# A change to a kernel

A Trainium2 kernel in raw Bass. Each change is traced through the code before it is run; then its result is given, and at the end why.

## The inputs

From the reference program:

~~~python
kernel_name = 'mk_macaron_d1_jaxref_r4_a49bb4'
_drawn_inputs = setup_inputs
def setup_inputs(seed: int=0):
    np.random.seed(seed)
    _w = jnp.asarray
    def _L0_attn_setup():
        import jax, jax.numpy as jnp
        import numpy as np
        B, T, D, H = (4, 512, 256, 16)
        HD = D // H
        EPS = 1e-05
        NEG = 10000000000.0
        key = jax.random.key(seed)
        k1, k2, k3 = jax.random.split(key, 3)
        return {'target': jax.random.normal(k1, (B, T, D), dtype=jnp.float32), 'w_qkv': jax.random.normal(k2, (D, 3 * D), dtype=jnp.float32) * 0.02, 'w_proj': jax.random.normal(k3, (D, D), dtype=jnp.float32) * (0.02 / np.sqrt(24.0)), 'b_proj': jnp.zeros((D,), dtype=jnp.float32), 'ln_gamma': jnp.ones((D,), dtype=jnp.float32), 'ln_beta': jnp.zeros((D,), dtype=jnp.float32)}
    _L0_attn_in = _L0_attn_setup()
    def _L0_ffn_setup():
        import jax, jax.numpy as jnp
        import numpy as np
        B, T, D_IN, D_OUT = (4, 512, 256, 256)
        N_EXPERTS, N_ACTIVE = (8, 2)
        key = jax.random.key(seed)
        k1, k2, k3, k4, k5 = jax.random.split(key, 5)
        s_in = 1.0 / np.sqrt(D_IN)
        x = jax.random.normal(k1, (B, T, D_IN), dtype=jnp.float32)
        w_router = jax.random.uniform(k2, (N_EXPERTS, D_IN), jnp.float32, -s_in, s_in)
        b_router = jax.random.uniform(k3, (N_EXPERTS,), jnp.float32, -s_in, s_in)
        w_experts = jax.random.uniform(k4, (N_EXPERTS, D_OUT, D_IN), jnp.float32, -s_in, s_in)
        b_experts = jax.random.uniform(k5, (N_EXPERTS, D_OUT), jnp.float32, -s_in, s_in)
        return {'x': x, 'w_router': w_router, 'b_router': b_router, 'w_experts': w_experts, 'b_experts': b_experts}
    _L0_ffn_in = _L0_ffn_setup()
    _d = {'L0_attn_target': _L0_attn_in['target'], 'L0_attn_w_qkv': _L0_attn_in['w_qkv'], 'L0_attn_w_proj': _L0_attn_in['w_proj'], 'L0_attn_b_proj': _L0_attn_in['b_proj'], 'L0_attn_ln_gamma': _L0_attn_in['ln_gamma'], 'L0_attn_ln_beta': _L0_attn_in['ln_beta'], 'L0_ffn_w_router': _L0_ffn_in['w_router'], 'L0_ffn_b_router': _L0_ffn_in['b_router'], 'L0_ffn_w_experts': _L0_ffn_in['w_experts'], 'L0_ffn_b_experts': _L0_ffn_in['b_experts']}
    _x0 = _d['L0_attn_target']
    _d['L0_attn_target'] = jax.random.normal(jax.random.fold_in(jax.random.key(seed), 1), (4, 1024, 256), dtype=_x0.dtype)
    del _x0
    return _d
def setup_inputs(seed=0):
    import zlib
    import numpy as np
    out = dict(_drawn_inputs(seed))
    spreads = {'L0_attn_b_proj': (0.0, 0.1),
     'L0_attn_ln_gamma': (1.0, 0.2),
     'L0_attn_ln_beta': (0.0, 0.1)}
    factors = {'L0_attn_w_qkv': 8.0, 'L0_attn_w_proj': 8.0}
    for name, (base, spread) in spreads.items():
        noise = np.random.default_rng([zlib.crc32(name.encode()), seed]).standard_normal(out[name].shape)
        drawn = base * np.exp(spread * noise) if base else spread * noise
        out[name] = jnp.asarray(drawn.astype(out[name].dtype))
    for name, factor in factors.items():
        out[name] = (out[name] * factor).astype(out[name].dtype)
    return out
~~~

## The kernel

This version passes the check below. Parts that the changes do not touch are left out, as marked.

~~~python
from contextlib import ExitStack
import concourse.bass as bass
import numpy as np
from concourse import mybir
F32 = mybir.dt.float32
F32R = mybir.dt.float32r
BF16 = mybir.dt.bfloat16
ALU = mybir.AluOpType
ACT = mybir.ActivationFunctionType
AX = mybir.AxisListType
ds = bass.ds
P = 128
BATCH, SEQ, D = 4, 1024, 256
TOK = BATCH * SEQ
NT = TOK // P
DK = D // P
NE = 8
HEADS, HD = 16, 16
CH = 512
TPC = CH // P
NCH = TOK // CH
EPS = 1e-5
GH = 4
HGS = HEADS // GH
NG = BATCH * HGS
KT = SEQ // P
SLOT = 32
SCALE = HD ** -0.5
MASKED = -1.0e30
ROWS = 6 * HD
MROWS = ROWS + 3
PARTS = ((0, 3), (3, 2), (5, 1))
EPIECES = NE * D // CH
WBANKS = 1 + EPIECES * DK
FIRST = (12, 22, 33, 36)
CREDIT = 8
def at(events):
    return max(events, 0) + CREDIT if isinstance(events, int) else events + CREDIT
class Group:
    def __init__(self, turn, u):
        self.turn, self.u = turn, u
        self.n = 3 * turn + u
    def __add__(self, k):
        return Group(self.turn + (self.u + k) // 3, (self.u + k) % 3)
# ... lines 45 to 48 left out
def build(nc, x, w_qkv, w_proj, b_proj, ln_gamma, ln_beta, w_router, b_router, w_experts, b_experts, out):
# ... lines 50 to 52 left out
    s.q_parts = nc.dram_tensor("q_parts", (3, D, TOK), BF16).ap()
    s.k_parts = nc.dram_tensor("k_parts", (3, D, TOK), BF16).ap()
    s.att_num = nc.dram_tensor("att_num", (D, TOK), F32).ap()
    s.att_rec = nc.dram_tensor("att_rec", (HEADS, TOK), F32).ap()
# ... lines 57 to 63 left out
    with ExitStack() as ctx:
        def sb(name, shape, dt=F32, scope=ctx):
            return scope.enter_context(nc.sbuf_tensor(name, shape, dt))
# ... lines 67 to 76 left out
        s.before = sb("before", [P, TPC * NE, NE])
# ... lines 78 to 83 left out
        s.banks = [ctx.enter_context(nc.psum_tensor(f"bank{n}", [P, CH], F32)) for n in range(8)]
# ... lines 85 to 89 left out
            def _(sp):
                front.sync(sp)
                for one in back.every:
                    sp.sem_inc(one, CREDIT)
                back.sync(sp)
            @block.gpsimd
            def _(pool):
                front.gpsimd(pool)
                back.gpsimd(pool)
            @block.scalar
            def _(act):
                front.scalar(act)
                back.scalar(act)
            @block.tensor
            def _(pe):
                front.tensor(pe)
                back.tensor(pe)
            @block.vector
            def _(dve):
                front.vector(dve)
                back.vector(dve)
def ffn(nc, s, ctx, a, first):
    tag = "a" if first else "c"
    offset = s.behind_v if first else s.v_at
    def sb(name, shape, dt=F32):
        nonlocal offset
        here, size = offset, int(np.prod(shape[1:])) * (2 if dt == BF16 else 4)
        offset += -(-size // 32) * 32
        return nc.alloc_sbuf_tensor_at(f"{tag}_{name}", shape, dt, offset=here)
    every = []
    def sem(name):
        every.append(ctx.enter_context(nc.semaphore(f"{tag}_{name}")))
        return every[-1]
    q = Signals()
    if first:
        def once(name):
            return ctx.enter_context(nc.semaphore(name))
        q.x_in = [once(f"x_in{n}") for n in range(3)]
        q.experts_in = [once(f"experts_in{n}") for n in range(EPIECES)]
        q.router_in, q.bias_in, q.qk_in, q.v_in = once("router_in"), once("bias_in"), once("qk_in"), once("v_in")
        q.later_in = once("later_in")
        q.consts, q.bias_zero, q.bias_step, q.bias_placed = once("consts"), once("bias_zero"), once("bias_step"), once("bias_placed")
        q.w_turned, q.w_hi, q.w_lo, q.wqk_hi, q.wqk_lo = once("w_turned"), once("w_hi"), once("w_lo"), once("wqk_hi"), once("wqk_lo")
    q.normed_stats, q.normed_aggr, q.std_done = sem("normed_stats"), sem("normed_aggr"), sem("std_done")
    q.rstd_done, q.norm_ready, q.xh_ready = sem("rstd_done"), sem("norm_ready"), sem("xh_ready")
# ... lines 135 to 206 left out
    def slots(engine, slot):
        slot(0, 0, 0)
        with engine.Fori(0, pairs) as i:
            for u in range(1, 3):
                slot(2 * i + u, u % 2, i + u // 2)
        for c in range(1 + 2 * pairs, last_slot + 1):
            slot(c, c % 2, c // 2)
    def takes_first(c, n):
        return first and isinstance(c, int) and c == NCH - 1 and n < FIRST[0] // TPC
    def exists(c):
        return not isinstance(c, int) or 0 <= c < NCH
    def tiles(c):
        return ds(TPC * c, TPC)
    def norm_stats(dve, src, m, st_, mv_, n_st, n_ag):
        for t in range(TPC):
            last = dve.bn_stats(st_[:, t, :], src(t))
        last.then_inc(n_st, 1)
        dve.wait_ge(n_st, at(m + 1))
        dve.sem_inc(q.apart, 1)
        for t in range(TPC):
            last = dve.bn_aggr(mv_[:, t, :], st_[:, t, :])
        last.then_inc(n_ag, 1)
    def norm_scale(dve, m, mv_, std_, out_ln, n_sd, n_rc, n_rd):
        dve.wait_ge(n_sd, at(m + 1))
        dve.reciprocal(out_ln[:, :, 0:1], std_[:]).then_inc(n_rc, 1)
        dve.wait_ge(n_rc, at(m + 1))
        dve.scalar_tensor_tensor(out=out_ln[:, :, 1:2], in0=mv_[:, :, 0:1], scalar=-1.0, in1=out_ln[:, :, 0:1],
                                 op0=ALU.mult, op1=ALU.mult).then_inc(n_rd, 1)
    def std_of(act, m, mv_, std_, n_ag, n_sd):
        act.wait_ge(n_ag, at(m + 1))
        act.activation(std_[:], mv_[:, :, 1:2], ACT.Sqrt, bias=s.eps[:, 0:1]).then_inc(n_sd, 1)
    def normalize(act, dst, src, ln_, done):
        for t in range(TPC):
            last = act.activation(dst[:, t, :], src(t), ACT.Identity, scale=ln_(t, 0), bias=ln_(t, 1))
        last.then_inc(done, 1)
    def row(c, t):
        return ds(TPC * c + t, 1)
    def xs_tile(m):
        return lambda t: s.xs[:, row(m, t), :].rearrange("p a d -> p (a d)")
    def ln2_of(m):
        return lambda t, n: s.ln2[:, row(m, t), n:n + 1].rearrange("p a b -> p (a b)")
    def transpose_chunk(dst, src):
        for h in range(DK):
            for t in range(TPC):
                last = nc.tensor.transpose(dst[h][:, t * P:(t + 1) * P], src[:, t, h * P:(h + 1) * P], s.ident[:])
        return last
    def pair_product(out_, w, wcols, xv, xcols, x_moves):
        steps = [(a, b, h) for h in range(DK) for a, b in ((0, 0), (0, 1), (1, 0))]
        for n, (a, b, h) in enumerate(steps):
            wa, xa_ = w[a][:, h, wcols], xv[b][:, h, xcols]
            last = nc.tensor.matmul(out_, wa if x_moves else xa_, xa_ if x_moves else wa,
                                    start=(n == 0), stop=(n == len(steps) - 1))
        return last
    def ring_wait(pe, c, i):
        if i >= 4:
            pe.wait_ge(q.combined, at(32 * c + 2 * (i - 3) if exists(c) else 32 * NCH))
            if not exists(c):
                pe.wait_ge(q.qk_rest, at(4 * (c - 2) + (i - 16) + 1))
        else:
            pe.wait_ge(q.combined, at(32 * (c - 1) + 2 * (13 + i)))
            if first:
                pe.wait_ge(q.qk_rest, at(4 * (c - 2) + i + 1))
    def sync(sp):
        if first:
            def load_x(n, lo, hi):
                sp.dma_start(s.xs[:, lo * TPC:hi * TPC, :], s.x_in[:, lo * TPC:hi * TPC, :]).then_inc(q.x_in[n], 16)
# ... lines 273 to 291 left out
        def load_attention(m, par):
            cols = ds(CH * m, CH)
            sp.wait_ge(q.att_ready, at(m - 1))
            loaded = (q.num_loaded0, q.num_loaded1)[par]
            sp.dma_start(num[par][:], s.att_num[:, cols].rearrange("(k p) n -> p k n", p=P)).then_inc(loaded, 16)
            for h in range(DK):
                rows = s.att_rec[h * KT:(h + 1) * KT, cols].unsqueeze(1).broadcast_to([KT, HD, CH])
                sp.dma_start(rec[par][:, h, :], rows).then_inc(loaded, 16)
        def store_parts(m):
            for j in range(4):
                dst = (s.q_parts, s.k_parts)[j // 2]
                sp.wait_ge(q.qk_lo, at(4 * m + j + 1))
                sp.dma_start(dst[:, (j % 2) * P:(j % 2 + 1) * P, ds(CH * m, CH)].rearrange("a p n -> p a n"),
                             part[j][:]).then_inc(q.stored[j], 16)
        def slot(c, par, nth):
            if first:
                if isinstance(c, int) and c == NCH:
                    sp.wait_ge(q.ffn_bank, at(16 * NCH))
                    a.load(sp, Group(0, 1))
                if isinstance(c, int) and c == NCH - 2:
                    for j in range(4):
                        sp.wait_ge(q.stored[j], at(16 * (SEQ // CH)))
# ... lines 314 to 322 left out
            def lead(early, block):
                if (early, block) == (1, 0):
                    sp.wait_ge(a.v_copied, at(NG))
                    for u in range(3):
                        sp.wait_ge(a.stored[u], at(16 * GH * HGS))
                        sp.wait_ge(a.rec_stored[u], at(16 * GH * HGS))
                    load_attention(0, 0)
                    load_attention(1, 1)
                if (early, block) == (0, -1):
                    load_attention(2, 0)
# ... lines 333 to 338 left out
    def gpsimd(pool):
# ... lines 340 to 350 left out
        def clear_masks():
            for par in range(2):
                pool.memset(mask[par][:], 0.0).then_inc(q.mask_zero, 1)
        def add_tiles(c, which):
            for t in which:
                pool.wait_ge(q.combined, at(8 * (TPC * c + t) + 8))
                pool.sem_inc(q.apart, 1)
                pool.tensor_tensor(s.xs[:, row(c, t), :].rearrange("p a d -> p (a d)"), acc[t % 2][0][:],
                                   acc[t % 2][1][:], ALU.add).then_inc(q.x_ready, 1)
        def low_parts(m):
            for j in range(4):
                pool.wait_ge(q.qk_mid, at(4 * m + j + 1))
                pool.tensor_tensor(part[j][:, 2, :], rest[j % 2][:], part[j][:, 1, :],
                                   ALU.subtract).then_inc(q.qk_lo, 1)
        def add_bias(m):
            pool.wait_ge(q.resid_ready, at(m + 1))
            pool.wait_ge(q.xa_ready, at(2 * m))
            wide = s.bproj[:].unsqueeze(1).broadcast_to([P, TPC, D])
            pool.tensor_tensor(residb[:], resid[:], wide, ALU.add).then_inc(q.resid_bias, 1)
        def shift_x(m):
            pool.wait_ge(q.x2_ready, at(m))
            pool.sem_inc(q.apart, 1)
            pool.tensor_tensor(xb[:], s.xs[:, tiles(m), :], s.beta[:].unsqueeze(1).broadcast_to([P, TPC, D]),
                               ALU.add).then_inc(q.x_shifted, 1)
        def affine_add(m):
            pool.wait_ge(q.y_ready, at(m + 1))
            pool.tensor_tensor(yg[:], yn[:], s.gamma[:].unsqueeze(1).broadcast_to([P, TPC, D]),
                               ALU.mult).then_inc(q.scaled, 1)
            pool.wait_ge(q.scaled, at(m + 1))
            pool.wait_ge(q.x_shifted, at(m + 1))
            pool.sem_inc(q.apart, 1)
            pool.tensor_tensor(s.xs[:, tiles(m), :], yg[:], xb[:], ALU.add).then_inc(q.x2_ready, 1)
        def slot(c, par, nth):
            if first:
                if exists(c):
                    add_tiles(c, range(TPC))
                if exists(c - 1):
                    low_parts(c - 1)
                if isinstance(c, int) and c == NCH - 2:
                    a.ready_group0(pool)
            else:
# ... lines 392 to 401 left out
            def lead(early, block):
                if (early, block) == (0, 2):
                    clear_masks()
                if (early, block) == (1, 4):
                    pool.wait_ge(a.expd, at(a.nexp * (NG - 2)))
                    shift_x(0)
                if (early, block) == (1, 6):
                    add_bias(0)
                if (early, block) == (0, 3):
                    add_bias(1)
                if (early, block) == (0, 4):
                    shift_x(1)
# ... lines 414 to 416 left out
        slots(pool, slot)
        if first:
            pool.wait_ge(q.qk_bank, at(4 * NCH))
    def scalar(act):
        def weights_hi(banks):
            for k in banks:
                act.wait_ge(q.w_turned, k + 1)
                if k == 0:
                    src, dst = ring[0][:, 0:DK * NE], s.wr[0][:].rearrange("p k e -> p (k e)")
                else:
                    n, half = divmod(k - 1, DK)
                    src, dst = ring[k % 4][:], s.we[0][:, half, n * CH:(n + 1) * CH]
                act.activation(dst, src, ACT.Copy).then_inc(q.w_hi, 1)
        def split_hi(m, par):
            act.wait_ge(q.turned, at(m + 1))
            act.wait_ge(q.ffn_bank, at(16 * (m - 1)))
            for h in range(DK):
                act.activation(xt[par][0][:, h, :], pt[h][:], ACT.Copy).then_inc(q.hi_ready, 1)
        def logits_out(m):
            act.wait_ge(q.router_done, at(m + 1))
            act.wait_ge(q.logits_turned, at(m))
            act.activation(logits_t[:], pr[0:NE, :], ACT.Identity, bias=s.brouter[:, 0:1]).then_inc(q.logits_ready, 1)
        def mask_out(m, par):
            act.wait_ge(q.mask_turned, at(m + 1))
            act.wait_ge(q.bias_done, at(2 * (m - 1)))
            act.activation(mask_t[par][:], pr_b[:], ACT.Copy).then_inc(q.maskt_ready, 1)
        def bias_out(c, pair):
            act.wait_ge(q.bias_done, at(2 * c + pair + 1))
            act.wait_ge(q.combined, at(8 * (TPC * (c - 1) + 2 * pair + 2)))
            act.activation(ybias[pair][:].rearrange("p t d -> p (t d)"), pb[:], ACT.Copy).then_inc(q.bias_ready, 1)
        def spread(m):
            std_of(act, m, mv, std, q.normed_aggr, q.std_done)
        def norm(m):
            act.wait_ge(q.norm_ready, at(m + 1))
            act.wait_ge(q.turned, at(m))
            act.sem_inc(q.apart, 1)
            normalize(act, xh, xs_tile(m), lambda t, n: ln[:, t, n:n + 1], q.xh_ready)
        def norm2(m):
            std_of(act, m, mv2, std2, q.aggr2, q.std2)
            act.wait_ge(q.norm2, at(m + 1))
            act.wait_ge(q.turned2, at(m))
            act.sem_inc(q.apart, 1)
            normalize(act, xh2, xs_tile(m), ln2_of(m), q.xh2_ready)
        def split2(m):
            act.wait_ge(q.turned2, at(m + 1))
            act.wait_ge(q.v_bank, at(2 * m))
            act.wait_ge(q.qk_bank, at(4 * m))
            act.wait_ge(q.lo2_ready, at(m))
            for h in range(DK):
                act.activation(xt2[:, h, :], pt[h][:], ACT.Copy)
                last = act.activation(xt2r[0][:, h, :], pt[h][:], ACT.Copy)
            last.then_inc(q.hi2_ready, 1)
        def v_out(m):
            for pair in range(2):
                act.wait_ge(q.v_bank, at(2 * m + pair + 1))
                act.sem_inc(q.apart, 1)
                act.activation(s.v_all[:, ds(TPC * m + 2 * pair, 2), :], pt[pair][:].rearrange("p (t d) -> p t d", d=D),
                               ACT.Copy).then_inc(q.v_ready, 1)
        def qk_hi(m, j):
            act.wait_ge(q.qk_bank, at(4 * m + j + 1))
            act.wait_ge(q.stored[j], at(16 * m))
            act.activation(part[j][:, 0, :], ring[j][:], ACT.Copy).then_inc(q.qk_hi, 1)
        def qk_mid(m, j):
            act.wait_ge(q.qk_rest, at(4 * m + j + 1))
            act.activation(part[j][:, 1, :], rest[j % 2][:], ACT.Copy).then_inc(q.qk_mid, 1)
        def residual(m):
            act.wait_ge(q.resid_bias, at(m))
            act.sem_inc(q.apart, 1)
            normalize(act, resid, xs_tile(m), ln2_of(m), q.resid_ready)
        def norm3(m):
            std_of(act, m, mv3, std3, q.aggr3, q.std3)
            act.wait_ge(q.norm3, at(m + 1))
            act.wait_ge(q.scaled, at(m))
            normalize(act, yn, lambda t: xa[:, t, :], lambda t, n: ln3[:, t, n:n + 1], q.y_ready)
        def slot(c, par, nth):
            if exists(c):
                bias_out(c, 0)
            if first and exists(c - 1):
                norm2(c - 1)
            if not first and exists(c + 2):
                norm3(c + 2)
            if exists(c + 1):
                split_hi(c + 1, 1 - par)
                logits_out(c + 1)
            if exists(c):
                bias_out(c, 1)
            if first and exists(c - 1):
                split2(c - 1)
                v_out(c - 1)
            if not first and exists(c + 3):
                residual(c + 3)
            if exists(c + 2):
                spread(c + 2)
            if exists(c + 1):
                mask_out(c + 1, 1 - par)
            if exists(c + 2):
                norm(c + 2)
            if first and exists(c - 1):
                for j in (0, 2):
                    qk_hi(c - 1, j)
                    qk_hi(c - 1, j + 1)
                    qk_mid(c - 1, j)
                    qk_mid(c - 1, j + 1)
        if first:
            act.dma_start(wr_in[:], s.w_router).then_inc(q.router_in, 16)
            act.dma_start(be_in[:], s.b_experts).then_inc(q.bias_in, 16)
            act.dma_start(s.brouter[:], s.b_router).then_inc(q.router_in, 16)
            act.dma_start(wqk_in, s.w_qk).then_inc(q.qk_in, 16)
            act.dma_start(s.wv[:], s.w_v).then_inc(q.v_in, 16)
            act.wait_ge(q.consts, 3)
            act.activation(unused[:], s.eps[:, 0:1], ACT.Sqrt)
            weights_hi((0,))
            spread(0)
            norm(0)
            weights_hi(range(1, 5))
            split_hi(0, 0)
            weights_hi(range(5, WBANKS))
            act.wait_ge(q.router_in, 2 * 16)
            act.sem_inc(q.apart, 1)
            logits_out(0)
            act.wait_ge(q.qk_in, 16)
            act.activation(s.wqk[0][:], wqk_in, ACT.Copy).then_inc(q.wqk_hi, 1)
            mask_out(0, 0)
            spread(1)
            norm(1)
        else:
            def lead(early, block):
                if (early, block) == (1, 5):
                    act.wait_ge(a.v_copied, at(NG))
                    residual(0)
                if (early, block) == (0, 2):
                    residual(1)
                if (early, block) == (0, 1):
                    std_of(act, 0, mv3, std3, q.aggr3, q.std3)
                if (early, block) == (0, 5):
                    std_of(act, 0, mv, std, q.normed_aggr, q.std_done)
                    std_of(act, 1, mv3, std3, q.aggr3, q.std3)
                if (early, block) == (0, 7):
                    split_hi(0, 0)
                if (early, block) == (0, 8):
                    logits_out(0)
            a.scalar(act, lead)
            mask_out(0, 0)
            spread(1)
            norm(1)
        slots(act, slot)
        if first:
            for j in range(4):
                act.wait_ge(q.stored[j], at(16 * NCH))
    def tensor(pe):
        def turn(m):
            pe.wait_ge(q.xh_ready, at(m + 1))
            if first:
                pe.wait_ge(q.v_ready, at(2 * (m - 2)))
            elif isinstance(m, int):
                pe.wait_ge(q.xa_ready, at(2 * min(m + 2, NCH)))
            else:
                pe.wait_ge(q.xa_ready, at(2 * (m + 2)))
            pe.wait_ge(q.lo_ready, at(2 * m))
            transpose_chunk(pt, xh).then_inc(q.turned, 1)
        def router(m, par):
            pe.wait_ge(q.lo_ready, at(2 * m + 2))
            pe.wait_ge(q.maskt_ready, at(m))
            pair_product(pr[0:NE, :], s.wr, slice(0, NE), xt[par], slice(0, CH), True).then_inc(q.router_done, 1)
        def turn_logits(m):
            pe.wait_ge(q.logits_ready, at(m + 1))
            pe.sem_inc(q.apart, 1)
            for t in range(TPC):
                last = nc.tensor.transpose(pr[:, t * NE:(t + 1) * NE], logits_t[:, t * P:(t + 1) * P],
                                           s.ident[0:NE, 0:NE])
            last.then_inc(q.logits_turned, 1)
        def turn_mask(m, par):
            pe.wait_ge(q.mask_ready, at(m + 1))
            nc.tensor.transpose(pr_b[:], mask[par][:].rearrange("p t e -> p (t e)"),
                                s.ident_b[:]).then_inc(q.mask_turned, 1)
        def bias(c, par, pair):
            pe.wait_ge(q.maskt_ready, at(c + 1))
            pe.wait_ge(q.bias_ready, at(2 * c + pair))
            for i in range(2):
                last = nc.tensor.matmul(pb[:, i * D:(i + 1) * D], mask_t[par][:], s.bias_rows[:, 2 * pair + i, :],
                                        start=True, stop=True)
            last.then_inc(q.bias_done, 1)
        def experts(c, par, t, which=range(4)):
            for n in which:
                ring_wait(pe, c, 4 * t + n)
                pair_product(ring[n][:], s.we, slice(n * CH, (n + 1) * CH), xt[par], slice(t * P, (t + 1) * P),
                             False).then_inc(q.ffn_bank, 1)
                if (t, n) == (TPC - 1, 2) and exists(c + 1):
                    turn_mask(c + 1, 1 - par)
                if takes_first(c, n):
                    if (t, n) == (0, 0):
                        pe.wait_ge(a.consts, at(2))
                        pe.wait_ge(q.maskt_ready, at(NCH))
                    a.first_scores(pe, FIRST[0] // TPC * t + n, FIRST[0] // TPC * t + n + 1)
        def turn2(m):
            pe.wait_ge(q.xh2_ready, at(m + 1))
            pe.wait_ge(q.lo_ready, at(2 * min(m + 3, NCH) if isinstance(m, int) else 2 * (m + 3)))
            pe.wait_ge(q.v_ready, at(2 * m))
            transpose_chunk(pt, xh2).then_inc(q.turned2, 1)
        def values(m):
            pe.wait_ge(q.hi2_ready, at(m + 1))
            for pair in range(2):
                for i in range(2):
                    for h in range(DK):
                        t = 2 * pair + i
                        last = nc.tensor.matmul(pt[pair][:, i * D:(i + 1) * D], xt2[:, h, t * P:(t + 1) * P],
                                                s.wv[:, h, :], start=(h == 0), stop=(h == DK - 1))
                last.then_inc(q.v_bank, 1)
        def queries_keys(m, c):
            pe.wait_ge(q.lo2_ready, at(m + 1))
            for j in range(4):
                ring_wait(pe, c, 16 + j)
                pair_product(ring[j][:], s.wqk, slice(j * P, (j + 1) * P), xt2r, slice(0, CH),
                             True).then_inc(q.qk_bank, 1)
        def project(m, par, pairs=(0, 1)):
            pe.wait_ge(q.att_ready, at(m + 1))
            pe.wait_ge(q.lo_ready, at(2 * (m - 1) if not isinstance(m, int) or m > 1 else 0))
            pe.wait_ge(q.xa_ready, at(2 * m))
            for pair in pairs:
                for i in range(2):
                    for h in range(DK):
                        t = 2 * pair + i
                        last = nc.tensor.matmul(pt[pair][:, i * D:(i + 1) * D], att[par][:, h, t * P:(t + 1) * P],
                                                s.wp[:, h, :], start=(h == 0), stop=(h == DK - 1))
                last.then_inc(q.proj_bank, 1)
        def slot(c, par, nth):
            if not first and exists(c + 2):
                project(c + 2, par)
            if first and isinstance(c, int) and c == 0:
                experts(0, 0, 0, (0, 1))
                turn_mask(0, 0)
                experts(0, 0, 0, (2,))
                pe.wait_ge(q.bias_placed, 16 * 3 * TPC)
                bias(0, 0, 0)
                experts(0, 0, 0, (3,))
            elif exists(c):
                bias(c, par, 0)
                experts(c, par, 0)
            if exists(c + 1):
                turn(c + 1)
            if exists(c):
                experts(c, par, 1)
            if exists(c + 1):
                router(c + 1, 1 - par)
            if first and not exists(c):
                pe.wait_ge(q.bias_ready, at(2 * NCH))
                pe.wait_ge(q.qk_rest, at(4 * (NCH - 1)))
                a.first_scores(pe, FIRST[0], FIRST[1])
            if first and exists(c - 1):
                turn2(c - 1)
            if first and not exists(c):
                a.first_scores(pe, FIRST[1], FIRST[2])
            if exists(c):
                bias(c, par, 1)
                experts(c, par, 2)
            if exists(c + 1):
                turn_logits(c + 1)
            if first and exists(c - 1):
                values(c - 1)
            if first and not exists(c):
                a.first_scores(pe, FIRST[2], FIRST[3])
                pe.wait_ge(a.mread, at(FIRST[3]))
            if exists(c):
                experts(c, par, 3)
            if first and exists(c - 1):
                queries_keys(c - 1, c)
        def turn_weights(banks):
            for k in banks:
                if k >= 4:
                    pe.wait_ge(q.w_lo, k - 3)
                if k == 0:
                    pe.wait_ge(q.router_in, 2 * 16)
                    for h in range(DK):
                        last = nc.tensor.transpose(ring[0][:, h * NE:(h + 1) * NE], wr_in[:, h * P:(h + 1) * P],
                                                   s.ident[0:NE, 0:NE])
                else:
                    n, half = divmod(k - 1, DK)
                    pe.wait_ge(q.experts_in[n], 16)
                    for i in range(4):
                        last = nc.tensor.transpose(ring[k % 4][:, i * P:(i + 1) * P],
                                                   we_in[:, 4 * n + i, half * P:(half + 1) * P], s.ident[:])
                last.then_inc(q.w_turned, 1)
        if first:
            pe.wait_ge(q.consts, 4)
            turn_weights(range(5))
            turn(0)
            turn_weights(range(5, WBANKS))
            pe.wait_ge(q.w_lo, 1)
            router(0, 0)
            turn_logits(0)
            pe.wait_ge(q.w_lo, WBANKS)
            pe.wait_ge(q.v_in, 16)
            pe.wait_ge(q.wqk_lo, 1)
        else:
            def lead(early, block):
                if (early, block) == (1, 10):
                    pe.wait_ge(a.mread, at(a.max_banks))
                    project(0, 0, (0,))
                if (early, block) == (1, 11):
                    project(0, 0, (1,))
                if (early, block) == (0, 2):
                    project(1, 1, (0,))
                if (early, block) == (0, 3):
                    project(1, 1, (1,))
                if (early, block) == (0, 6):
                    turn(0)
                if (early, block) == (0, 8):
                    router(0, 0)
                if (early, block) == (0, 9):
                    turn_logits(0)
            a.tensor(pe, lead)
            turn_mask(0, 0)
            pe.wait_ge(a.expd, at(a.nexp * NG))
            pe.wait_ge(a.o_copied, at(2 * NG))
        slots(pe, slot)
        if first:
            pe.wait_ge(q.v_ready, at(2 * NCH))
            pe.wait_ge(q.qk_rest, at(4 * NCH))
    def vector(dve):
        def weights_lo(banks):
            for k in banks:
                dve.wait_ge(q.w_hi, k + 1)
                if k == 0:
                    src = ring[0][:, 0:DK * NE]
                    hi, lo = (w[:].rearrange("p k e -> p (k e)") for w in s.wr)
                else:
                    n, half = divmod(k - 1, DK)
                    src = ring[k % 4][:]
                    hi, lo = (w[:, half, n * CH:(n + 1) * CH] for w in s.we)
                dve.tensor_tensor(lo, src, hi.bitcast(F32), ALU.subtract).then_inc(q.w_lo, 1)
        def bias_parts():
            dve.wait_ge(q.bias_in, 16)
            dve.tensor_copy(be_part[:, 0, :], be_in[:]).then_inc(q.bias_step, 1)
            dve.wait_ge(q.bias_step, 1)
            dve.tensor_tensor(be_rest[:], be_in[:], be_part[:, 0, :], ALU.subtract).then_inc(q.bias_step, 1)
            dve.wait_ge(q.bias_step, 2)
            dve.tensor_copy(be_part[:, 1, :], be_rest[:]).then_inc(q.bias_step, 1)
            dve.wait_ge(q.bias_step, 3)
            dve.tensor_tensor(be_part[:, 2, :], be_rest[:], be_part[:, 1, :], ALU.subtract).then_inc(q.bias_step, 1)
        def norm(m):
            if first and isinstance(m, int) and m <= 2:
                dve.wait_ge(q.x_in[m], 16)
                dve.sem_inc(q.apart, 1)
            if not first:
                dve.wait_ge(q.x2_ready, at(m + 1))
                dve.sem_inc(q.apart, 1)
            norm_stats(dve, xs_tile(m), m, st, mv, q.normed_stats, q.normed_aggr)
        def scale(m):
            norm_scale(dve, m, mv, std, ln, q.std_done, q.rstd_done, q.norm_ready)
        def norm2(m):
            dve.wait_ge(q.x_ready, at(TPC * m + TPC))
            dve.sem_inc(q.apart, 1)
            norm_stats(dve, xs_tile(m), m, st2, mv2, q.st2, q.aggr2)
            norm_scale(dve, m, mv2, std2, s.ln2[:, tiles(m), :], q.std2, q.rstd2, q.norm2)
        def split_lo(m, par):
            for h in range(DK):
                dve.wait_ge(q.hi_ready, at(2 * m + h + 1))
                dve.tensor_tensor(xt[par][1][:, h, :], pt[h][:], xt[par][0][:, h, :].bitcast(F32),
                                  ALU.subtract).then_inc(q.lo_ready, 1)
        def split2(m):
            dve.wait_ge(q.hi2_ready, at(m + 1))
            dve.wait_ge(q.qk_bank, at(4 * m))
            dve.tensor_tensor(xt2r[1][:], xt2[:], xt2r[0][:].bitcast(F32), ALU.subtract).then_inc(q.lo2_ready, 1)
        def ranks(m, par):
            dve.wait_ge(q.logits_turned, at(m + 1))
            dve.tensor_copy(logits[:], pr[:, 0:TPC * NE]).then_inc(q.logits_copied, 1)
            dve.wait_ge(q.logits_copied, at(m + 1))
            other = logits[:].rearrange("p (t e) -> p t e", e=NE).unsqueeze(2).broadcast_to([P, TPC, NE, NE])
            own = logits[:].unsqueeze(2).broadcast_to([P, TPC * NE, NE])
            wide = lambda a: a[:].rearrange("p (t e) f -> p t e f", e=NE)
            own4 = own.rearrange("p (t e) f -> p t e f", e=NE)
            dve.tensor_tensor(wide(eq), other, own4, ALU.is_equal).then_inc(q.rank_step, 1)
            dve.tensor_tensor(wide(gt), other, own4, ALU.is_gt).then_inc(q.rank_step, 1)
            dve.wait_ge(q.rank_step, at(5 * m + 1))
            dve.tensor_tensor(wins[:], eq[:], s.before[:], ALU.mult).then_inc(q.rank_step, 1)
            dve.wait_ge(q.rank_step, at(5 * m + 3))
            dve.tensor_tensor(eq[:], wins[:], gt[:], ALU.add).then_inc(q.rank_step, 1)
            dve.wait_ge(q.rank_step, at(5 * m + 4))
            dve.tensor_reduce(rank[:], eq[:], AX.X, ALU.add).then_inc(q.rank_step, 1)
            dve.wait_ge(q.rank_step, at(5 * m + 5))
            dve.wait_ge(q.mask_zero, at(2))
            dve.wait_ge(q.mask_turned, at(m - 1))
            copies = rank[:].rearrange("p (t e) -> p t e", e=NE).unsqueeze(2).broadcast_to([P, TPC, 3, NE])
            dve.tensor_scalar(mask[par][:, :, 0:3 * NE].rearrange("p t (a e) -> p t a e", e=NE), copies,
                              2.0, 0.5, ALU.is_lt, ALU.mult).then_inc(q.mask_ready, 1)
        def combine(c, par, t):
            done = 8 * (TPC * c + t)
            for n in range(4):
                dve.wait_ge(q.ffn_bank, at(16 * c + 4 * t + n + 1))
                if n == 0:
                    dve.wait_ge(q.bias_ready, at(2 * c + t // 2 + 1))
                    dve.wait_ge(q.mask_ready, at(c + 1))
                    dve.wait_ge(q.x_ready, at(TPC * c + t - 1))
                for i in range(2):
                    dst = acc[t % 2][i]
                    if n:
                        dve.wait_ge(q.combined, at(done + 2 * (n - 1) + i + 1))
                        base = dst[:]
                    else:
                        base = (ybias[t // 2][:, t % 2, :], xs_tile(c)(t))[i]
                    dve.scalar_tensor_tensor(out=dst[:], in0=ring[n][:, i * D:(i + 1) * D],
                                             scalar=mask[par][:, t, 2 * n + i:2 * n + i + 1], in1=base,
                                             op0=ALU.mult, op1=ALU.add).then_inc(q.combined, 1)
                if takes_first(c, n):
                    a.first_reads(dve, FIRST[0] // TPC * t + n, FIRST[0] // TPC * t + n + 1)
        def qk_rests(m):
            for j in range(4):
                dve.wait_ge(q.qk_hi, at(4 * m + j + 1))
                dve.wait_ge(q.qk_lo, at(4 * m + j - 1))
                dve.tensor_tensor(rest[j % 2][:], ring[j][:], part[j][:, 0, :], ALU.subtract).then_inc(q.qk_rest, 1)
        def attended(m, par, nth):
            dve.wait_ge((q.num_loaded0, q.num_loaded1)[par], at(16 * 3 * (nth + 1)))
            dve.wait_ge(q.proj_bank, at(2 * (m - 1)))
            dve.tensor_tensor(att[par][:], num[par][:], rec[par][:], ALU.mult).then_inc(q.att_ready, 1)
        def add_residual(m):
            dve.wait_ge(q.resid_bias, at(m + 1))
            dve.wait_ge(q.y_ready, at(m))
            for pair in range(2):
                dve.wait_ge(q.proj_bank, at(2 * m + pair + 1))
                dve.tensor_tensor(xa[:, 2 * pair:2 * pair + 2, :], pt[pair][:].rearrange("p (t d) -> p t d", d=D),
                                  residb[:, 2 * pair:2 * pair + 2, :], ALU.add).then_inc(q.xa_ready, 1)
            dve.wait_ge(q.xa_ready, at(2 * m + 2))
            norm_stats(dve, lambda t: xa[:, t, :], m, st3, mv3, q.st3, q.aggr3)
        def scale3(m):
            norm_scale(dve, m, mv3, std3, ln3, q.std3, q.rstd3, q.norm3)
        def slot(c, par, nth):
            if first and exists(c - 1):
                norm2(c - 1)
            if first and not exists(c):
                a.first_reads(dve, FIRST[0], FIRST[1])
            if not first and exists(c + 2):
                add_residual(c + 2)
                scale3(c + 2)
            if exists(c):
                combine(c, par, 0)
            if exists(c + 1):
                split_lo(c + 1, 1 - par)
            if exists(c):
                combine(c, par, 1)
            if not first and exists(c + 3):
                attended(c + 3, 1 - par, nth + 1 + par)
            if exists(c):
                combine(c, par, 2)
            if exists(c + 1):
                ranks(c + 1, 1 - par)
            if first and exists(c - 1):
                split2(c - 1)
            if first and not exists(c):
                a.first_reads(dve, FIRST[1], FIRST[3])
            if exists(c + 2):
                norm(c + 2)
                scale(c + 2)
            if exists(c):
                combine(c, par, 3)
            if first and exists(c - 1):
                qk_rests(c - 1)
        if first:
            norm(0)
            bias_parts()
            scale(0)
            dve.wait_ge(q.consts, 5)
            dve.sem_inc(q.apart, 1)
            dve.tensor_copy(s.ident_b[:], s.ident[:]).then_inc(q.consts, 1)
            weights_lo(range(5))
            split_lo(0, 0)
            weights_lo(range(5, WBANKS))
            ranks(0, 0)
            dve.wait_ge(q.wqk_hi, 1)
            dve.tensor_tensor(s.wqk[1][:], wqk_in, s.wqk[0][:].bitcast(F32), ALU.subtract).then_inc(q.wqk_lo, 1)
            norm(1)
            scale(1)
        else:
            def scale_tiles(dst, src, ln_, done):
                for t in range(TPC):
                    last = dve.tensor_scalar(dst[:, t, :], src(t), ln_[:, t, 0:1], ln_[:, t, 1:2], ALU.mult, ALU.add)
                last.then_inc(done, 1)
            def sublayer(m):
                dve.wait_ge(q.norm3, at(m + 1))
                dve.wait_ge(q.x2_ready, at(m))
                dve.sem_inc(q.apart, 1)
                scale_tiles(yn, lambda t: xa[:, t, :], ln3, q.y_ready)
                dve.wait_ge(q.y_ready, at(m + 1))
                dve.tensor_tensor(yg[:], yn[:], s.gamma[:].unsqueeze(1).broadcast_to([P, TPC, D]),
                                  ALU.mult).then_inc(q.scaled, 1)
                dve.wait_ge(q.scaled, at(m + 1))
                dve.wait_ge(q.x_shifted, at(m + 1))
                dve.sem_inc(q.apart, 1)
                dve.tensor_tensor(s.xs[:, tiles(m), :], yg[:], xb[:], ALU.add).then_inc(q.x2_ready, 1)
            def lead(early, block):
                if (early, block) == (1, 24):
                    dve.wait_ge(a.v_copied, at(NG))
                    attended(0, 0, 0)
                    attended(1, 1, 0)
                if (early, block) == (0, 0):
                    add_residual(0)
                    scale3(0)
                    sublayer(0)
                    norm(0)
                    add_residual(1)
                    scale(0)
                    dve.wait_ge(q.norm_ready, at(1))
                    scale_tiles(xh, xs_tile(0), ln, q.xh_ready)
                    scale3(1)
                    sublayer(1)
                    split_lo(0, 0)
                    attended(2, 0, 1)
                    dve.wait_ge(q.resid_bias, at(2))
                    dve.sem_inc(q.apart, 1)
                    scale_tiles(resid, xs_tile(2), s.ln2[:, tiles(2), :], q.resid_ready)
                if (early, block) == (0, 2):
                    ranks(0, 0)
                    norm(1)
                    scale(1)
# ... lines 930 to 935 left out
def query_blocks():
    for i in range(KT):
        for lo in range(0, (i + 1) * P, CH):
            width = min(CH, (i + 1) * P - lo)
            yield i, lo, width, CH // width, lo + width == (i + 1) * P
def key_blocks():
    for half in range(SEQ // CH):
        for j in range((half + 1) * CH // P):
            start = max(0, j * P - half * CH)
            yield j, half, start, CH - start
def max_units():
    return [(i, lo, width, range(c, c + hp), diagonal) for i, lo, width, hp, diagonal in query_blocks()
            for c in range(0, GH, hp)]
def exp_units():
    return [[range(c, c + CH // width) for c in range(0, GH, CH // width)] for _, _, _, width in key_blocks()]
def attention(nc, s, ctx):
# ... lines 952 to 961 left out
    def sb(name, shape, dt=F32):
        nonlocal offset
        here, size = offset, int(np.prod(shape[1:])) * (2 if dt == BF16 else 4)
        offset += -(-size // 32) * 32
        return nc.alloc_sbuf_tensor_at(f"b_{name}", shape, dt, offset=here)
    a = Signals()
    a.every = every = []
    def sem(name):
        every.append(ctx.enter_context(nc.semaphore(f"b_{name}")))
        return every[-1]
# ... lines 972 to 1003 left out
    def slots(engine, slot):
        slot(Group(0, 0))
        with engine.Fori(0, (NG - 4) // 3) as i:
            for u in range(1, 4):
                slot(Group(i, 0) + u)
        for g in range(NG - 3, NG):
            slot(Group(0, 0) + g)
    def exists(g):
        return not isinstance(g.n, int) or 0 <= g.n < NG
    def lead_step(lead, g, block):
        if isinstance(g.n, int) and g.n >= NG - 2:
            lead(NG - 1 - g.n, block)
    def stream(g):
        rest = [(g + 1, n) for n in range(early, len(munits))] if exists(g + 1) else []
        new = [(g + 2, n) for n in range(early)] if exists(g + 2) else []
        turn = [(g + 1, None)] if exists(g + 1) else []
        return rest + new[:3] + turn + new[3:]
    first_stream = ([(Group(0, 0), n) for n in range(len(munits))] + [(Group(0, 1), n) for n in range(3)] + [(Group(0, 0), None)]
                    + [(Group(0, 1), n) for n in range(3, early)])
    def place(g, n):
        return nmax + early + nmax * g.n + n, (early + n) % 3
    def exp_bank(g, unit):
        return (nexp * g.u + unit) % 3
    unit0 = [sum(len(u) for u in eunits[:b]) for b in range(nkb + 1)]
    sel_blocks = [b for b, (j, half, start, width) in enumerate(keys) if half * CH + start == j * P]
    def load(sp, g):
        sp.wait_ge(escore, at(nexp * (g.n - 2)))
        head, tok = (g.n % HGS) * (GH * HD), (g.n // HGS) * SEQ
        for part, (piece, reps) in enumerate(PARTS):
            rows = slice(piece * HD, (piece + reps) * HD)
            q_src = s.q_parts[part, ds(head, GH * HD), ds(tok, SEQ)].rearrange("(c r) n -> r c n", r=HD)
            for a in range(reps):
                sp.dma_start(qs[g.u][(piece + a) * HD:(piece + a + 1) * HD, :, :], q_src).then_inc(loaded[g.u], 16)
                k_src = s.k_parts[a, ds(head, GH * HD), ds(tok, SEQ)].rearrange("(c r) n -> r c n", r=HD)
                sp.dma_start(ks[g.u][(piece + a) * HD:(piece + a + 1) * HD, :, :], k_src).then_inc(loaded[g.u], 16)
    def copy_values(pool, g):
        src = s.v_all[:, ds((g.n // HGS) * KT, KT), ds((g.n % HGS) * (GH * HD), GH * HD)]
        pool.tensor_copy(vs[g.u][:, :, :, 0:HD], src.rearrange("p j (c r) -> p j c r", r=HD)).then_inc(v_copied, 1)
    def ones(pool, u):
        pool.memset(vs[u][:, :, :, HD:SLOT], 1.0).then_inc(vones, 1)
        pool.wait_ge(vones, at(2 * u + 1))
        pool.memset(ks[u][ROWS:MROWS, :, :], 1.0).then_inc(vones, 1)
        pool.wait_ge(vones, at(2 * u + 2))
    def ready_group0(pool):
        pool.memset(masked_b[:], 0.0).then_inc(consts, 1)
        pool.wait_ge(consts, at(1))
        pool.affine_select(out=masked_b[:], in_=masked_b[:], compare_op=ALU.is_ge, fill=MASKED, base=0,
                           pattern=[[-1, P]], channel_multiplier=1).then_inc(consts, 1)
        pool.wait_ge(consts, at(2))
        ones(pool, 0)
        copy_values(pool, Group(0, 0))
# ... lines 1055 to 1072 left out
    def max_read(dve, entry, position, bank):
        g, n = entry
        dve.wait_ge(mscore, at(position + 1))
        if n is None:
            t, r, m = turned, turned_rest, mparts[g.u]
            dve.tensor_copy(t[:], ms[bank][0:GH * KT, 0:P]).then_inc(mread, 1)
            dve.wait_ge(mread, at(position + 1))
            if not (isinstance(g.turn, int) and g.turn == 0):
                dve.wait_ge(mplaced[g.u], at(16 * 3 * g.turn))
            dve.tensor_copy(m[:, 0, :], t[:]).then_inc(mpart, 1)
# ... lines 1083 to 1098 left out
    def first_bank(position):
        return 0 if position < FIRST[0] else position % 3
    def first_scores(pe, lo, hi):
        for position in range(lo, hi):
            if position < FIRST[0]:
                pe.wait_ge(mread, at(position))
            max_scores(pe, first_stream[position], position, first_bank(position))
    def first_reads(dve, lo, hi):
        for position in range(lo, hi):
            max_read(dve, first_stream[position], position, first_bank(position))
    def sync(sp, lead):
        def place_maxima(g):
            sp.wait_ge(mpart, at(5 * g.n + 5))
            for part in range(3):
                sp.dma_start(qs[g.u][ROWS + part:ROWS + part + 1, :, :].rearrange("a c n -> a (c n)"),
                             mparts[g.u][:, part, :]).then_inc(mplaced[g.u], 16)
        def store(g):
            head, tok = (g.n % HGS) * (GH * HD), (g.n // HGS) * SEQ
            sp.wait_ge(o_copied, at(2 * g.n + 2))
            for c in range(GH):
                sp.dma_start(s.att_num[ds(head + c * HD, HD), ds(tok, SEQ)],
                             oev[g.u][SLOT * c:SLOT * c + HD, :]).then_inc(stored[g.u], 16)
                sp.dma_start(den[g.u][SLOT * c:SLOT * (c + 1), :],
                             oev[g.u][SLOT * c + HD:SLOT * c + HD + 1, :]).then_inc(den_placed[g.u], 16)
        def store_inverse(g):
            tok = (g.n // HGS) * SEQ
            sp.wait_ge(inverted, at(g.n + 1))
            for c in range(GH):
                dst = s.att_rec[ds((g.n % HGS) * GH + c, 1), ds(tok, SEQ)].rearrange("a (p n) -> (a p) n", p=SLOT)
                sp.dma_start(dst, rcp[g.u][SLOT * c:SLOT * (c + 1), :]).then_inc(rec_stored[g.u], 16)
# ... lines 1129 to 1131 left out
        def slot(g):
            if exists(g + 2):
                load(sp, g + 2)
            lead_step(lead, g, -1)
            if exists(g + (-1)):
                store(g + (-1))
            lead_step(lead, g, 0)
            if exists(g + (-1)):
                store_inverse(g + (-1))
            if exists(g + 1):
                place_maxima(g + 1)
# ... lines 1143 to 1151 left out
        def slot(g):
            for b, (j, half, start, width) in enumerate(keys):
                if b in sel_blocks:
                    pool.wait_ge(expd, at(nexp * g.n + unit0[b + 1]))
                    pool.sem_inc(apart, 1)
                    part = probs[b % 3][:, :, 0:P]
                    pool.affine_select(out=part, in_=part, compare_op=ALU.is_ge, fill=0.0, base=0,
                                       pattern=[[0, GH], [1, P]], channel_multiplier=-1).then_inc(kept, 1)
                if b == 4 and exists(g + 1):
                    pool.wait_ge(summed, at(nkb * (g.n - 1)))
                    copy_values(pool, g + 1)
                lead_step(lead, g, b)
        slots(pool, slot)
    def scalar(act, lead):
        def copy_out(g, half):
            act.wait_ge(summed, at(nkb * g.n + (4 if half == 0 else nkb)))
            if isinstance(g.turn, int) and g.turn == 0:
                pass
            else:
                act.wait_ge(stored[g.u], at(16 * GH * g.turn))
                act.wait_ge(den_placed[g.u], at(16 * GH * g.turn))
            act.activation(oev[g.u][:, half * CH:(half + 1) * CH], os_[half][:], ACT.Copy).then_inc(o_copied, 1)
# ... lines 1174 to 1192 left out
        def exp_unit(g, b, n):
            j, half, start, width = keys[b]
            unit = unit0[b] + n
            if unit == 0:
                pe.wait_ge(mplaced[g.u], at(16 * 3 * (g.turn + 1)))
            pe.wait_ge(expd, at(nexp * g.n + unit - 2))
            for a, c in enumerate(eunits[b][n]):
                first_q = half * CH + start
                last = nc.tensor.matmul(es[exp_bank(g, unit)][:, a * width:(a + 1) * width],
                                        ks[g.u][:, c, j * P:(j + 1) * P], qs[g.u][:, c, first_q:first_q + width],
                                        start=True, stop=True)
            last.then_inc(escore, 1)
# ... lines 1205 to 1245 left out
        def invert(g):
            dve.wait_ge(den_placed[g.u], at(16 * GH * (g.turn + 1)))
            dve.wait_ge(rec_stored[g.u], at(16 * GH * g.turn))
            dve.reciprocal(rcp[g.u][:], den[g.u][:]).then_inc(inverted, 1)
        def slot(g):
            for at, entry in enumerate(stream(g)):
                max_read(dve, entry, *place(g, at))
                if at == 16 and exists(g + (-1)):
                    invert(g + (-1))
                lead_step(lead, g, at)
            if not stream(g):
                lead_step(lead, g, 0)
            if not stream(g) and exists(g + (-1)):
                invert(g + (-1))
# ... lines 1260 to 1268 left out
INPUTS = ("L0_attn_target", "L0_attn_w_qkv", "L0_attn_w_proj", "L0_attn_b_proj", "L0_attn_ln_gamma", "L0_attn_ln_beta",
          "L0_ffn_w_router", "L0_ffn_b_router", "L0_ffn_w_experts", "L0_ffn_b_experts")
def kernel(**inputs):
# ... lines 1272 to 1276 left out
    for name in INPUTS:
        a = np.ascontiguousarray(inputs[name])
        arrays[name] = a
        args.append(nc.dram_tensor(name, a.shape, mybir.dt.from_np(a.dtype), kind="ExternalInput").ap())
    out = nc.dram_tensor("out", (BATCH, SEQ, D), F32, kind="ExternalOutput").ap()
# ... lines 1282 to 1285 left out
~~~

## The check

Each version is built for the chip and then run in the instruction-level simulator with its race detector on. The run must end, and the outputs must be finite and agree with the reference within bounds. A version can fail by a data race, a semaphore race, a deadlock, NaN or inf, wrong values, a read of memory that it has not written, or a refusal by the build. The simulator fills memory that was never written with NaN and refuses most reads of bytes that still belong to an earlier tile. The race detector takes semaphore waits and drains, with what follows from them, as order. Queue order serves between TensorE's matmuls and transposes, except in the row-tile case below; on another engine it does not order a compute instruction's write after an earlier compute instruction's read, whatever the distance. It also counts as data races, when nothing orders them, two engines on one PSUM bank and 32-partition quadrant, reads included; two matmuls from different row tiles of one tiling mode into one bank and quadrant; and two Pool instructions in which different Q7 cores both read or both write the same 16 partitions, the cores being counted from each operand's start partition. A wait on an engine's compute instruction covers its earlier compute instructions. Most reads of SBUF or PSUM bytes last written under another tensor's name are refused, padding included.

## Change 1, to the kernel above

~~~diff
--- before.py
+++ after.py
@@ -649,6 +649,8 @@
                 pe.wait_ge(q.bias_placed, 16 * 3 * TPC)
                 bias(0, 0, 0)
                 experts(0, 0, 0, (3,))
+                pe.wait_ge(q.v_in, 16)
+                pe.wait_ge(q.wqk_lo, 1)
             elif exists(c):
                 bias(c, par, 0)
                 experts(c, par, 0)
@@ -705,8 +707,6 @@
             router(0, 0)
             turn_logits(0)
             pe.wait_ge(q.w_lo, WBANKS)
-            pe.wait_ge(q.v_in, 16)
-            pe.wait_ge(q.wqk_lo, 1)
         else:
             def lead(early, block):
                 if (early, block) == (1, 10):
~~~

### Trace

1. Hunk one: in front-FFN `tensor.slot`, in the branch for `first` with `c == 0`, `pe.wait_ge(q.v_in, 16)` and `pe.wait_ge(q.wqk_lo, 1)` are added after `experts(0, 0, 0, (3,))`. Hunk two: the same waits leave the preamble, where they followed `pe.wait_ge(q.w_lo, WBANKS)`. Buffers involved are `s.wv`, `s.wqk` and `wqk_in`. No operand, shape or bank changes.

2. Is the new place reached exactly once? `slots` calls `slot(0, 0, 0)` before `Fori`, with integer c = 0. The branch tests `first and isinstance(c, int) and c == 0`, so the front layer takes it once. The loop trips use c = 2i+1 and 2i+2, the last real chunk is c = 7, and then c = 8: none repeats the waits. The back layer never had them. Both semaphores come from `once`, outside `every`, and their constants 16 and 1 carry no credit. One DMA gives 16 and one DVE instruction gives 1.

3. Does a PE instruction now read `s.wv` or `s.wqk` before the waits? `s.wv` is read only in `values`, and `s.wqk` only in `queries_keys`. Both are guarded by `exists(c - 1)`, false at c = 0. Their first calls are `values(0)` and `queries_keys(0, 1)` in slot 1, behind the moved waits on the same queue. `wqk_lo` also implies `wqk_hi`, because DVE has `dve.wait_ge(q.wqk_hi, 1)` before the subtraction. Both halves are covered.

4. Which PE instructions now run ahead of the waits? They are `experts(0,0,0,(0,1))`, `turn_mask(0,0)`, expert piece 2, `bias(0,0,0)` and piece 3. The expert products read `s.we` and `xt[0]`. `q.w_lo, WBANKS` with WBANKS = 1 + 4·2 = 9 remains; each of those DVE subtractions waited for its `w_hi`, so hi, lo and the earlier reads of `ring[0..3]` are finished. `router(0,0)` already waited for `lo_ready` at(2), and each low part waited for its `hi_ready`, so both halves of `xt[0]` are ready.

5. Did `wqk_lo` also protect PSUM against `ranks(0,0)`, which reads `pr` just before it on DVE? `turn_mask` has `pe.wait_ge(q.mask_ready, at(m + 1))`, which is 9 for m = 0. That increment is on the last instruction of `ranks(0,0)`, after the `logits_copied` wait, so the `pr` read is complete even if `pr_b` shares its bank. `bias` waits for `maskt_ready` at(1) = 9, so ACT's read of `pr_b` and write of `mask_t[0]` are also done. The bias rows have their own wait, `bias_placed` at 16·3·4 = 192. The printed front lines have no earlier user of `pb`.

6. Can the new order form a cycle? DVE reaches `wqk_lo` after `ranks(0,0)` and `wqk_hi`. ACT issues `wqk_hi` before `mask_out(0,0)`. Neither needs anything from slot 0 of PE, so the count arrives. PE at `bias(0,0,0)` needs `mask_out`, which needs `mask_turned`, already issued by PE. `combine(0,0,0)` then drains the ring, but the first four pieces wait only on credit values 8. That chain closes without `wqk_lo`.

7. Could a write released by the early PE work land on `wqk_in` while DVE still reads it? The released writers are `mask_t[0]`, `ybias[0]` through `bias_done`, and `acc[0]` through `ffn_bank`. Formerly these followed `wqk_lo` transitively. DVE queue order alone would not protect `acc[0]` if it shared those bytes. The definition of `wqk_in` is left out. Its partner `s.wqk[0]` is sliced to 4·P = 512 columns with DK = 2, so the view is 4096 bytes per partition. `ybias[0]` is [P,2,256], 2048 bytes, `acc[0][i]` 1024, `mask_t[0]` smaller: none is one tensor that could hold that view.

8. What of the 4096-byte buffers? `xt[1]` is written by `split_hi(1, 1)` after `turned` at(2); `turn(1)` stands behind the moved waits. `xt2` and `xt2r` follow `turned2` in slot 1, and `v_all` follows `v_bank` in slot 1, also behind them. `xh2` follows `norm2`, a DVE increment later than `wqk_lo`, and a wait on it covers DVE's earlier reads. `part` follows `qk_bank` in slot 1. `xh` is rewritten by `norm(1)` behind `norm_ready` at(2), again later on DVE than `wqk_lo`. These close for any of those aliases.

9. Weighing: the consumers stay behind the waits, and the early PE work has its own waits. The riskiest new access is the release of `ybias[0]` and `acc[0]` before the `wqk_in` read is known complete; the sizes in step 7 speak against overlap, though the layout line is unseen. The riskiest PSUM access, `turn_mask(0,0)`, closes on `q.mask_ready`. The forecast is a pass.

Verdict before the run: it passes the check (chance of passing: 88 in 100).

### Result

The version passed the check.

## Why change 1 passed

A near version failed with a data race:

~~~text
RaceCondition: Single-core race (core 0)
READ(a_wv_88) without proper synchronization with prior op WRITE(a_wv_88) that updates v_in to 16, but this READ only waited on v_in >= 0. The prior op is SDMA packets on HWDGE queue of Activation (qActDynamicHW) engines 0,1,2,3,4,5,6,7,8,9,10,11,12,13,14,15 (#4 on engine 0).
Prior Instruction I-1980 : ACT DMACopy out=[dt.float32@a_wv_88_set:[[512, 128], [256, 2], [1, 256]]] in=[dt.float32@L0_attn_w_qkv_set+512:[[768, 128], [98304, 2], [1, 256]]] queue=qActDynamicHW mode=Copy oob_is_err=True cce_op=AluOpType.bypass single_packet=False ant_dge_precooked=True  update:S[v_in]+=16
[cut]
~~~

From that version to this one:

~~~diff
--- before.py
+++ after.py
@@ -615,7 +615,4 @@
             transpose_chunk(pt, xh2).then_inc(q.turned2, 1)
         def values(m):
-            if isinstance(m, int) and m == 0:
-                pe.wait_ge(q.v_in, 16)
-                pe.wait_ge(q.wqk_lo, 1)
             pe.wait_ge(q.hi2_ready, at(m + 1))
             for pair in range(2):
@@ -653,4 +650,6 @@
                 bias(0, 0, 0)
                 experts(0, 0, 0, (3,))
+                pe.wait_ge(q.v_in, 16)
+                pe.wait_ge(q.wqk_lo, 1)
             elif exists(c):
                 bias(c, par, 0)
~~~

The easiest place to break is the first read of `s.wv` in `values(0)`. `slots` traces `slot(0, 0, 0)` before `engine.Fori`, so the branch `first and isinstance(c, int) and c == 0` is taken at build time. It emits `pe.wait_ge(q.v_in, 16)` and `pe.wait_ge(q.wqk_lo, 1)` once, ahead of the loop on the PE queue. `values` and `queries_keys` first run in slot 1, behind them.

In the near version the same two waits stood in `values` under `if isinstance(m, int) and m == 0:`. Chunk 0 is reached there through `slot(2 * i + u, ...)` with u = 1, so m comes from the loop index and is no Python integer. The test is false at build time and no wait is emitted. The message fits: the read of `a_wv_88` "only waited on v_in >= 0" after the ACT DMA that raises `v_in` to 16. The reader is likely the `s.wv[:, h, :]` matmul, since the message does not name it.

The rule comes from the code: a Python `isinstance` test picks instructions at tracing time, not per loop trip. The DMA page adds that only the full 16 means the data has landed.

On a chip. No chip run of this version is shown, and a pass in the simulator leaves that open.

The trace in hindsight. The forecast was right. Step 3 decided it, with step 2 showing that the branch is traced once, with an integer c. Steps 7 and 9 are false about `ybias[0]` and `acc[0]`: neither write is released before the `wqk_in` read is known complete. Before `bias_out(0, 0)`, ACT passes `norm(1)`, which waits for `norm_ready` at(2), a DVE increment later than `wqk_lo`. Before `combine(0, 0, 0)`, DVE itself waits for `normed_stats` at(2) in `norm(1)`, and that covers its earlier subtraction. Of the three writers named, only `mask_t[0]` is newly released. The recounts agree: `bias_placed` 16·3·4 = 192, `mask_ready` at(1) = 9, and the first four ring waits all clamp to at(0) = 8. For `mask_t[0]`, step 7 rested on the left-out definition of `wqk_in`. Its size argument rules out one tensor holding the whole view, not a partial overlap. The passing run settles that doubt for the simulator only.

To carry over. When a wait moves under a Python test on a chunk index, check that the index is a Python integer where that chunk is traced, and that the wait precedes the first reader on the same queue.
